# A change to a kernel

A Trainium2 kernel in raw Bass. Each change is traced through the code before it is run; then its result is given, and at the end why.

## The inputs

From the reference program:

~~~python
kernel_name = 'mk_adaln_d1_jaxref_r4_ee8f5a'
_drawn_inputs = setup_inputs
def setup_inputs(seed: int=0):
    np.random.seed(seed)
    _w = jnp.asarray
    def _L0_attn_setup():
        import jax, jax.numpy as jnp
        import numpy as np
        DIM = 256
        HEADS = 16
        HEAD_DIM = DIM // HEADS
        SCALE = float(HEAD_DIM ** (-0.25))
        ROPE_BASE = 10000.0
        def apply_rope(x):
            B, N, H, D = x.shape
            half = D // 2
            inv_freq = 1.0 / ROPE_BASE ** (jnp.arange(half, dtype=jnp.float32) / half)
            freqs = jnp.arange(N, dtype=jnp.float32)[:, None] * inv_freq[None, :]
            cos = jnp.cos(freqs)[None, :, None, :].astype(x.dtype)
            sin = jnp.sin(freqs)[None, :, None, :].astype(x.dtype)
            x1, x2 = (x[..., :half], x[..., half:])
            return jnp.concatenate([x1 * cos - x2 * sin, x1 * sin + x2 * cos], axis=-1)
        key = jax.random.key(seed)
        k1, k2, k3 = jax.random.split(key, 3)
        x = jax.random.normal(k1, (4, 1024, DIM), dtype=jnp.float32)
        w_qkv = jax.random.normal(k2, (DIM, 3 * DIM), dtype=jnp.float32) * 0.02
        w_out = jax.random.normal(k3, (DIM, DIM), dtype=jnp.float32) * 0.02
        return {'x': x, 'w_qkv': w_qkv, 'w_out': w_out}
    _L0_attn_in = _L0_attn_setup()
    def _L0_ffn_setup():
        import jax, jax.numpy as jnp
        import numpy as np
        B, S, D, H, E = (2, 512, 256, 1024, 8)
        key = jax.random.key(seed)
        k0, k1, k2, k3 = jax.random.split(key, 4)
        x = jax.random.normal(k0, (B, S, D), dtype=jnp.float32)
        router_w = jax.random.normal(k1, (E, D), dtype=jnp.float32) * 0.02
        w1 = jax.random.normal(k2, (E, D, H), dtype=jnp.float32) * 0.02
        w2 = jax.random.normal(k3, (E, H, D), dtype=jnp.float32) * 0.02
        return {'x': x, 'router_w': router_w, 'w1': w1, 'w2': w2}
    _L0_ffn_in = _L0_ffn_setup()
    _L0_c = _w((lambda *s: np.random.randn(*s).astype(np.float32) * 0.05)(8, 256))
    _L0_wmod = _w((lambda *s: np.random.randn(*s).astype(np.float32) * 0.05)(256, 6 * 256) * 256 ** (-0.5))
    _d = {'L0_attn_x': _L0_attn_in['x'], 'L0_attn_w_qkv': _L0_attn_in['w_qkv'], 'L0_attn_w_out': _L0_attn_in['w_out'], 'L0_ffn_router_w': _L0_ffn_in['router_w'], 'L0_ffn_w1': _L0_ffn_in['w1'], 'L0_ffn_w2': _L0_ffn_in['w2'], 'L0_c': _L0_c, 'L0_wmod': _L0_wmod}
    _x0 = _d['L0_attn_x']
    _d['L0_attn_x'] = jax.random.normal(jax.random.fold_in(jax.random.key(seed), 1), (8, 512, 256), dtype=_x0.dtype)
    del _x0
    return _d
def setup_inputs(seed=0):
    import zlib
    import numpy as np
    out = dict(_drawn_inputs(seed))
    spreads = {}
    factors = {'L0_attn_w_qkv': 8.0,
     'L0_attn_w_out': 8.0,
     'L0_ffn_router_w': 3.299,
     'L0_ffn_w1': 2.946,
     'L0_ffn_w2': 2.867,
     'L0_c': 2.839,
     'L0_wmod': 2.832}
    for name, (base, spread) in spreads.items():
        noise = np.random.default_rng([zlib.crc32(name.encode()), seed]).standard_normal(out[name].shape)
        drawn = base * np.exp(spread * noise) if base else spread * noise
        out[name] = jnp.asarray(drawn.astype(out[name].dtype))
    for name, factor in factors.items():
        out[name] = (out[name] * factor).astype(out[name].dtype)
    return out
~~~

## The kernel

This version passes the check below. Parts that the changes do not touch are left out, as marked.

~~~python
from contextlib import ExitStack
import numpy as np
import concourse.bass as bass
from concourse import mybir
ALU = mybir.AluOpType
ACT = mybir.ActivationFunctionType
AX_X = mybir.AxisListType.X
F32 = mybir.dt.float32
F16 = mybir.dt.float16
I32 = mybir.dt.int32
U32 = mybir.dt.uint32
P = 128
B, S, D = 8, 512, 256
NH, HD = 16, 16
E, H = 8, 1024
KT = D // P
MT = H // P
CPB = S // P
NC = B * CPB
T = B * S
VW = HD + 1
HG = 8
EW = KT * H
PIECE = 2 * EW // CPB
CUT = PIECE // 2
MAXB = (2 * T + E * (P - 1)) // P
UC = 8
TB = -(-MAXB // UC) * UC
# ... lines 29 to 32 left out
WS = 64.0
Q_SCALE = float(HD ** -0.25)
# ... lines 35 to 37 left out
ORDER_DVE = (("t1", 4), ("stats", 0), ("mv", 0), ("den", 3), ("xc", 0), ("at", 3), ("h", 0), ("sloq", 1),
             ("m1", 2), ("stl", 1), ("stats2", 4), ("mv2", 4), ("xc2", 4), ("wlo2", 1), ("rope", 0),
             ("kTs", 1), ("vlo", 0), ("h2", 4), ("wlo", 0), ("m0", 1), ("f", 0))
ORDER_POOL = (("x1", 4), ("rs", 0), ("slok", 1), ("hlo", 0), ("ml0", 2), ("alo", 3), ("rs2", 4), ("R", 0),
              ("ml1", 2), ("h2lo", 4))
ORDER_ACT = (("shi", 1), ("mh0", 2), ("ahi", 3), ("hhi", 0), ("h2Te", 5), ("sth", 1), ("hTe", 0), ("qTs", 1),
# ... lines 44 to 50 stand in the diff
        self.n = self.b * unroll + self.c
        self.p = self.c % 2
        self.pairs = self.b * (unroll // 2) + self.c // 2
    def slot(self, count):
        return self.c % count, self.b * (self.unroll // count) + self.c // count
    def back(self, k):
        return At(self.b, self.c - k, self.unroll)
    def inside(self, count):
        return not isinstance(self.n, int) or 0 <= self.n < count
def wait(eng, sem, value, most=None):
    if isinstance(value, int):
        if most is not None:
            value = min(value, most)
        if value <= 0:
            return
    eng.wait_ge(sem, value)
def adaln_block(nc, x, w_qkv, w_out, router_w, w1, w2, c_in, wmod, rope_cos, rope_sin, out):
    ctx = ExitStack()
    with ctx:
        def sb(name, shape, dt=F32):
# ... lines 71 to 82 stand in the diff
        before = sb("before", [P, P], F16)
        ones = sb("ones", [P, P], F16)
        consts = sb("consts", [P, 2])
        eps, minus_half = consts[:, 0:1], consts[:, 1:2]
        cos_t = sb("cos_t", [P, CPB, HD // 2])
        sin_t = sb("sin_t", [P, CPB, 2, HD // 2])
        wqhi = sb("wqhi", [P, KT, 3 * D], F16)
        wqlo = sb("wqlo", [P, KT, 3 * D], F16)
        wohi = sb("wohi", [P, KT, D], F16)
        wolo = sb("wolo", [P, KT, D], F16)
        rwhi = sb("rwhi", [P, KT, E], F16)
        rwlo = sb("rwlo", [P, KT, E], F16)
# ... lines 95 to 97 left out
        logits = sb("logits", [P, E, NC])
        xt = sb("xt", [P, 2 * CPB * D])
# ... lines 100 to 103 left out
        h16 = sb("h16", [P, 2, D], F16)
        hT = sb("hT", [P, 2, D], F16)
        ra = sb("ra", [P, 2 * D])
        rb = sb("rb", [P, 2 * D])
        h = rb[:, 0:D]
        feat = sb("feat", [P, 2 * D])
        v16 = sb("v16", [P, CPB, 2, NH, VW], F16)
        qst = sb("qst", [P, NH, 4, HD], F16)
        kst = sb("kst", [P, NH, 4, HD], F16)
        qstT = sb("qstT", [P, 8 * P], F16)
        kstT = sb("kstT", [P, 8 * P], F16)
        am = sb("am", [P, 2, 2, 4 * P])
        amhi = sb("amhi", [P, 2, 2, 4 * P], F16)
        amlo = sb("amlo", [P, 2, 2, 4 * P], F16)
        state = sb("state", [P, 2, 2, NH * VW], F16)
        den = sb("den", [P, 2, NH])
        attn = ra[:, 0:D]
        a16 = sb("a16", [P, 2, D], F16)
        aT = sb("aT", [P, 2, D], F16)
        x1 = sb("x1", [P, 2, D])
        h2 = sb("h2", [P, D])
        h2_16 = sb("h2_16", [P, 2, 2, D], F16)
        h2T = sb("h2T", [P, 2, D], F16)
# ... lines 127 to 129 left out
        small = feat[:, 0:14 * NC].rearrange("p (k i) -> p k i", k=14)
        slot_i = ra[:, 0:4 * NC].bitcast(I32).rearrange("p (u k i) -> p u k i", u=2, k=2)
        slot_f = ra[:, 4 * NC:8 * NC].rearrange("p (u k i) -> p u k i", u=2, k=2)
        w_q = wqlo[:, :, :].rearrange("p k n -> p (k n)").bitcast(F32)
        block_e, gidx, sidx, cwT = (w_q[:, i * TB:(i + 1) * TB] for i in range(4))
        block_e, gidx, sidx = (t.bitcast(I32) for t in (block_e, gidx, sidx))
        gi = sb("gi", [P, GB], U32)
# ... lines 137 to 143 stand in the diff
        x16 = qstT[:, :].rearrange("p (q n) -> p q n", q=2)
        yw = x1
        b_place = am[:, :, :, :].rearrange("p g o n -> p (g o n)")[:, 0:2 * 4 * P].rearrange(
            "p (w k i t) -> p w k i t", w=2, k=2, i=2)
        b_block = amhi[:, :, :, :].rearrange("p g o n -> p (g o n)").bitcast(F32)[:, 0:2 * 4 * TB].rearrange(
            "p (w k i j) -> p w k i j", w=2, k=2, i=2)
# ... lines 150 to 172 stand in the diff
                            " state sth stl ear sc0 m0 mh0 ml0 sc1 m1 mh1 ml1 pv0 pv1 den rec at ahi alo aT aTe pj"
                            " t1 x1 st2 mv2 ve2 rs2 xc2 h2 h2hi h2lo h2T h2Te lg lge whi wlo wlo2")
        s_x = [sem(f"s_x{c}") for c in range(CPB)]
        s_moda = sem("s_moda")
# ... lines 177 to 183 left out
        s_pool = sem("s_pool")
        s_dve = sem("s_dve")
        s_pe = sem("s_pe")
        s_act = sem("s_act")
# ... lines 188 to 194 stand in the diff
        out_rows = out.rearrange("b s d -> (b s) d")
        w1_v = w1.rearrange("e (k p) h -> p e k h", p=P)
        w2_v = w2.rearrange("e (m p) d -> p e m d", p=P)
        MOD = {k: i * D for i, k in enumerate(("sa", "ca", "ga", "sb", "cb", "gb"))}
        def x_slot(a):
            return xt[:, bass.ds((a.b % 2) * (CPB * D) + a.c * D, D)]
        def own(t, u):
            return t.rearrange("p (j u w) -> p j u w", u=2, w=VW)[64 * u:64 * u + 64, :, u, :]
        def steps_of(order, works):
            def step(a):
                for name, back in order:
                    m = a.back(back)
                    if m.inside(NC):
                        works[name](m)
            return step
        def steps_a(eng, step, after_first=None):
            for c in range(2 * CPB):
                step(At(0, c, CPB))
                if c == 0 and after_first:
                    after_first()
            with eng.Fori(2, B - 1) as b:
                for c in range(CPB):
                    step(At(b, c, CPB))
            for c in range(CPB + LAG_A):
                step(At(B - 1, c, CPB))
        def steps_b(eng, step):
            for c in range(2):
                step(At(0, c, 2))
            with eng.Fori(1, NC // 4 - 1) as b:
                for c in range(2):
                    step(At(b, c, 2))
            for c in range(2):
                step(At(NC // 4 - 1, c, 2))
        def steps_c(eng, step):
            for c in range(UC):
                step(At(0, c, UC))
            with eng.Fori(1, MAXB // UC) as b:
                for c in range(UC):
                    step(At(b, c, UC))
            for c in range(MAXB % UC + LAG_C):
                step(At(MAXB // UC, c, UC))
        class Chain:
            def __init__(self, eng, sem_):
                self.eng, self.sem, self.n = eng, sem_, 0
            def __call__(self, ins):
                self.n += 1
# ... lines 241 to 248 stand in the diff
            eng.sem_inc(s_carry, 1)
        POOL_CONST = 16
        ACT_EXP, ACT_W, ACT_EXP2 = 1, 4, 5
        MOD_BANK = (1, 5, 6)
        PE_T, PE_MOD_A, PE_MOD, PE_RANK, PE_TABLE = 1, 2, 3, 4, 5
        @block.vector
        def _(dve):
# ... lines 256 to 258 left out
            link(v.tensor_scalar(c_exp, c_exp, 1.0, None, ALU.add))
            link(v.reciprocal(c_exp, c_exp))
            link(v.tensor_tensor(c_silu, c_raw, c_exp, ALU.mult))
            marks["silu"] = link.n
            dve.wait_ge(s_pe, PE_T)
            link(v.tensor_copy(cT, bank[0][:, 0:KT * B].rearrange("p (k b) -> p k b", k=KT)))
            rw_ps = bank[0][:, KT * B:KT * (B + E)].rearrange("p (k e) -> p k e", k=KT)
            link(v.tensor_scalar(rwhi[:, :, :], rw_ps, WS, None, ALU.mult))
            link(v.scalar_tensor_tensor(out=rwlo[:, :, :], in0=rw_ps, scalar=WS, in1=rwhi[:, :, :],
                                        op0=ALU.mult, op1=ALU.subtract))
            marks["t"] = link.n
            def modulation(rows):
                for k, add in rows:
                    o = MOD[k]
                    src = bank[MOD_BANK[o // 512]][0:B, o % 512:o % 512 + D]
                    dst = mod_s[o // (4 * D)][:, o % (4 * D):o % (4 * D) + D]
                    if add is None:
                        link(v.tensor_scalar(gate_s, src, 0.0, 2.0, ALU.is_ge, ALU.mult))
                        link(v.tensor_copy(gate_a, src))
                        link(v.scalar_tensor_tensor(out=gate_a, in0=gate_a, scalar=-1.0, in1=gate_a,
                                                    op0=ALU.mult, op1=ALU.max))
                        link(v.tensor_scalar(gate_a, gate_a, GATE_MIN, None, ALU.max))
# ... lines 281 to 293 left out
            def stats(src, k, done):
                v.bn_stats(st[:, k, :], src).then_inc(a_[done], 1)
            def mean_var(m, k, ready, free, done):
                wait(dve, a_[ready], m.n + 1)
                wait(dve, a_[free], m.n)
                carry(dve)
                v.bn_aggr(mv[:, k, :], st[:, k, :]).then_inc(a_[done], 1)
            def centred(src, k, dst, rows, done):
                v.scalar_tensor_tensor(out=dst, in0=src, scalar=mv[:, k, 0:1], in1=rows[:, D:2 * D],
                                       op0=ALU.subtract, op1=ALU.mult).then_inc(a_[done], 1)
            def modulated(m, k, dst, rows, centre, ready, done):
                wait(dve, a_[centre], m.n + 1)
                wait(dve, a_[ready], m.n + 1)
                v.scalar_tensor_tensor(out=dst, in0=dst, scalar=rstd[:, k:k + 1], in1=rows[:, 0:D],
                                       op0=ALU.mult, op1=ALU.add).then_inc(a_[done], 1)
            def low(dst, src, high, done):
                v.tensor_tensor(dst, src, high, ALU.subtract).then_inc(a_[done], 1)
# ... lines 311 to 332 left out
            def rope(m):
# ... lines 334 to 342 left out
                for o in range(2):
                    last = v.tensor_tensor(rbv[:, :, o, :], qk[:, :, 1 - o, :],
                                           sin_t[:, m.c, o:o + 1, :].broadcast_to([P, 2 * NH, half_d]), ALU.mult)
                last.then_inc(a_["rope"], 1)
            def features(m):
                wait(dve, a_["exp"], m.n + 1)
                v.scalar_tensor_tensor(out=feat[:, :], in0=feat[:, :], scalar=1.0, in1=rb[:, :],
                                       op0=ALU.min, op1=ALU.add).then_inc(a_["f"], 1)
# ... lines 351 to 354 left out
            def k_copy(m):
                wait(dve, a_["Tk"], m.n + 1)
                wait(dve, a_["sc1"], m.n)
                v.tensor_copy(kstT[:, :], bank[6][:, :].bitcast(F16)).then_inc(a_["kTs"], 1)
            def mask(m, g):
                wait(dve, a_[f"sc{g}"], m.n + 1)
                wait(dve, a_[f"ml{g}"], m.n)
                for odd in range(2):
                    last = v.tensor_tensor(am[:, g, odd, :].rearrange("p (h t) -> p h t", t=P),
# ... lines 364 to 366 left out
                last.then_inc(a_[f"m{g}"], 1)
# ... lines 368 to 378 left out
            def quotient(m):
# ... lines 380 to 384 left out
                v.tensor_tensor(attn[:, :].rearrange("p (h d) -> p h d", d=HD), sums[:, :, 0:HD],
                                den[:, 1, :].rearrange("p (h u) -> p h u", u=1).broadcast_to([P, NH, HD]),
                                ALU.mult).then_inc(a_["at"], 1)
            def gated(m):
# ... lines 389 to 391 left out
                v.scalar_tensor_tensor(out=x1[:, m.p, :], in0=bank[2][:, 0:D], scalar=1.0 / WS,
                                       in1=mod_g[:, :], op0=ALU.mult, op1=ALU.mult).then_inc(a_["t1"], 1)
# ... lines 394 to 396 left out
            def second_centre(m):
                wait(dve, a_["mv2"], m.n + 1)
                wait(dve, a_["h2lo"], m.n)
                if m.c == 0:
# ... lines 401 to 410 stand in the diff
                "stats": first_stats, "mv": lambda m: mean_var(m, 0, "st", "h", "mv"), "xc": first_centre,
                "h": first_modulated, "vlo": v_low, "rope": rope, "f": features, "sloq": q_low, "kTs": k_copy,
                "m0": lambda m: mask(m, 0), "m1": lambda m: mask(m, 1), "stl": state_low,
# ... lines 414 to 416 left out
                "wlo": lambda m: weights_low(m, 0, "wlo"), "wlo2": lambda m: weights_low(m, 1, "wlo2")}))
            ec = [E, NC]
            def tile(k):
                return stage[:, :, :].rearrange("p q n -> p (q n)")[:, 256 * k:256 * (k + 1)]
            def full(k):
                return tile(k).rearrange("p (e i) -> p e i", e=E)
# ... lines 423 to 432 left out
            start, cnt, nblk, nblk_c, base = (small[:, k, 0:E] for k in range(9, 14))
# ... lines 434 to 441 left out
            link(v.tensor_reduce(rs, over_e(prob), AX_X, ALU.add))
# ... lines 443 to 496 left out
            for c in range(UC - 2, -1, -1):
                link(v.scalar_tensor_tensor(out=digits, in0=digits, scalar=float(E), in1=eight[:, :, c],
                                            op0=ALU.mult, op1=ALU.add))
            G = TB // UC
            link(v.tensor_copy(block_e[:, 0:G], digits))
            link(v.tensor_copy(block_e[:, G:2 * G - 1], eight[:, 0:-1, UC - 1]))
            link(v.tensor_scalar(block_e[:, G:2 * G - 1], block_e[:, G:2 * G - 1], 3 * UC, None,
# ... lines 504 to 506 left out
            def two_chunks(a):
                def slots_of(u, n):
                    return slot_f[:, u, :, bass.ds(2 * a.n, 2)].rearrange("p k (i u) -> p k i u", u=1)\
# ... lines 510 to 522 left out
            link(v.tensor_copy(cwT[:, :], table[:, 1, :]))
            link(v.tensor_scalar(tok, table[:, 0, :], -1.0, None, ALU.add))
            link(v.tensor_scalar(pad, table[:, 0, :], 0.0, float(NOWHERE + 1), ALU.is_equal, ALU.mult))
            link(v.tensor_scalar(gidx[:, :], tok, 0.0, None, ALU.max))
            link(v.tensor_tensor(sidx[:, :], tok, pad, ALU.add))
            def load_gi(m):
# ... lines 529 to 557 stand in the diff
                        h_ = slice(g * 512, g * 512 + 512)
                        v.tensor_tensor(glo[:, a.p, h_], g32[:, a.p, h_], ghi[:, a.p, h_], ALU.subtract)\
                            .then_inc(c_[done], 1)
            steps_c(dve, step_c)
        @block.gpsimd
        def _(pool):
# ... lines 564 to 568 left out
            link(g.memset(ident[:, :], 0.0))
# ... lines 570 to 574 left out
            for t in (ident, ident16):
# ... lines 576 to 580 left out
            link(g.iota(iota_i[:, :], pattern=[[1, P]], base=0, channel_multiplier=0))
            link(g.tensor_copy(iota_f[:, :], iota_i[:, :]))
            assert link.n == POOL_CONST, link.n
            link(g.iota(tile_i[:, :], pattern=[[P, NC]], base=0, channel_multiplier=0))
            link(g.tensor_copy(tile_f[:, :], tile_i[:, :]))
            link(g.iota(tile_i[:, :], pattern=[[P, NC]], base=1, channel_multiplier=1))
            link(g.tensor_copy(id1[:, :], tile_i[:, :]))
            link(g.iota(iota_i[:, 0:E], pattern=[[-1, E]], base=E, channel_multiplier=0))
            link(g.tensor_copy(rev[:, :], iota_i[:, 0:E]))
            def root(k, ready, mid, done, count):
                wait(pool, ready, count)
                g.tensor_tensor(var[:, k:k + 1], mv[:, k, 1:2], eps[:, :], ALU.add).then_inc(mid, 1)
                wait(pool, mid, count)
                g.tensor_tensor(rstd[:, k:k + 1], var[:, k:k + 1], minus_half[:, :], ALU.pow)\
                    .then_inc(done, 1)
# ... lines 596 to 606 left out
            def low(dst, src, high, done):
                g.tensor_tensor(dst, src, high, ALU.subtract).then_inc(a_[done], 1)
# ... lines 609 to 612 left out
            def h_low(m):
# ... lines 614 to 619 left out
            def k_low(m):
                wait(pool, a_["shi"], m.n + 1)
                f = feat[:, D:2 * D].rearrange("p (h u d) -> p h u d", h=NH, u=1)
                low(kst[:, :, 2:4, :], f.broadcast_to([P, NH, 2, HD]), kst[:, :, 0:2, :], "slok")
            def residual(m):
                wait(pool, a_["t1"], m.n + 1)
                g.tensor_tensor(x1[:, m.p, :], x1[:, m.p, :], x_slot(m), ALU.add).then_inc(a_["x1"], 1)
            def rotated(m):
                wait(pool, a_["rope"], m.n + 1)
                g.tensor_tensor(ra[:, :], ra[:, :], rb[:, :], ALU.add).then_inc(a_["R"], 1)
            steps_a(pool, steps_of(ORDER_POOL, {
                "rs": first_root, "hlo": h_low, "slok": k_low, "R": rotated, "ml0": lambda m: scores_low(m, 0),
# ... lines 632 to 634 left out
            def two_chunks(a):
                i = bass.ds(2 * a.n, 2)
                wait(pool, b_["block"], a.n + 1)
                wait(pool, b_["mm"], a.n - 1)
                for q, val in enumerate((id1[:, i].rearrange("p (k i) -> p k i", k=1).broadcast_to([P, 2, 2]),
                                         small[:, 5:7, i])):
                    last = g.tensor_tensor(b_rhs[:, a.p, :, :, q, :], b_block[:, a.p, :, :, :],
                                           val.rearrange("p k (i u) -> p k i u", u=1).broadcast_to([P, 2, 2, TB]),
                                           ALU.mult)
                last.then_inc(b_["rhs"], 1)
            steps_b(pool, two_chunks)
            pool.wait_ge(s_row[0], 16 * (NC // 2))
            pool.wait_ge(s_row[1], 16 * (NC // 2))
            pool.wait_ge(s_gb, 16)
            pool.wait_ge(s_out[0], 16 * (NC // 2))
# ... lines 650 to 663 stand in the diff
                    wait(pool, s_sc, 16 * m.n)
                    carry(pool)
# ... lines 666 to 674 stand in the diff
        def _(act):
            v = nc.scalar
            def copy(out_, in_, scale=1.0):
                return v.activation(out_, in_, ACT.Copy, scale=scale)
            act.wait_ge(s_ld["c"], 16)
            v.activation(c_exp, c_raw, ACT.Exp, scale=-1.0).then_inc(s_act, 1)
            act.wait_ge(s_ld["wq"], 16 * KT)
            for k in range(KT):
                copy(wqhi[:, k, :], wq_raw[k], WS).then_inc(s_act, 1)
            act.wait_ge(s_ld["wo"], 16)
            copy(wohi[:, :, :], wo_raw, WS).then_inc(s_act, 1)
            act.wait_ge(s_pool, POOL_CONST)
            def parts(t):
                return t.bitcast(F16).rearrange("p (q n) -> p q n", q=2)
            def earlier_done(m):
                prev = m.back(1)
                if prev.inside(NC) and prev.c > 0:
                    wait(act, a_["ear"], (CPB - 1) * prev.b + prev.c)
            def h_high(m):
                wait(act, a_["h"], m.n + 1)
                wait(act, a_["hT"], m.n)
                copy(h16[:, 0, :], h[:, :]).then_inc(a_["hhi"], 1)
            def h_copy(m):
                wait(act, a_["hT"], m.n + 1)
                wait(act, a_["v"], m.n)
                copy(hT[:, :, :], parts(bank[0][:, 0:D])).then_inc(a_["hTe"], 1)
            def v_high(m):
                wait(act, a_["v"], m.n + 1)
                wait(act, a_["pv1"], m.n - CPB + 1)
                copy(v16[:, m.c, 0, :, 0:HD], bank[2][:, 0:D].rearrange("p (h d) -> p h d", d=HD), 1.0 / WS)\
                    .then_inc(a_["vhi"], 1)
            def relu_exp(m):
# ... lines 707 to 710 left out
                v.activation(feat[:, :], ra[:, :], ACT.Exp).then_inc(a_["exp"], 1)
            def stack_high(m):
# ... lines 713 to 719 left out
                copy(kst[:, :, 0:2, :], f[:, 1].broadcast_to([P, NH, 2, HD])).then_inc(a_["shi"], 1)
            def q_copy(m):
# ... lines 722 to 724 left out
                copy(qstT[:, :], bank[3][:, :].bitcast(F16)).then_inc(a_["qTs"], 1)
            def scores_high(m, g):
                wait(act, a_[f"m{g}"], m.n + 1)
                wait(act, a_[f"pv{g}"], m.n)
                copy(amhi[:, g, :, :], am[:, g, :, :]).then_inc(a_[f"mh{g}"], 1)
            def state_high(m):
# ... lines 731 to 734 left out
                copy(own(state[:, m.p, 0, :], 0), own(bank[4][:, 0:NH * VW], 0))
                copy(own(state[:, m.p, 0, :], 1), own(bank[4][:, 0:NH * VW], 1)).then_inc(a_["sth"], 1)
            def attention_high(m):
                wait(act, a_["at"], m.n + 1)
                wait(act, a_["aT"], m.n)
                copy(a16[:, 0, :], attn[:, :]).then_inc(a_["ahi"], 1)
            def attention_copy(m):
                wait(act, a_["aT"], m.n + 1)
                wait(act, a_["pj"], m.n)
                copy(aT[:, :, :], parts(bank[0][:, 0:D])).then_inc(a_["aTe"], 1)
            def h2_high(m):
# ... lines 746 to 748 left out
                copy(h2_16[:, m.p, 0, :], h2[:, :]).then_inc(a_["h2hi"], 1)
            def h2_copy(m):
                wait(act, a_["h2T"], m.n + 1)
                wait(act, a_["lg"], m.n)
                copy(h2T[:, :, :], parts(bank[0][:, 0:D])).then_inc(a_["h2Te"], 1)
            def logits_out(m):
                wait(act, a_["lg"], m.n + 1)
                copy(logits[:, :, bass.ds(m.n, 1)], bank[0][:, 0:E].rearrange("p (e u) -> p e u", u=1), 1.0 / WS)\
# ... lines 757 to 764 stand in the diff
                "ahi": attention_high, "aTe": attention_copy, "h2hi": h2_high, "h2Te": h2_copy,
                "lge": logits_out, "whi": weights_high}))
            act.wait_ge(s_dve, marks["shift"])
# ... lines 768 to 782 stand in the diff
            t = nc.tensor
            def mm3(dst, xhi_, xlo_, whi, wlo, start=True, stop=True):
                t.matmul(dst, xhi_, whi, start=start, stop=False)
                t.matmul(dst, xhi_, wlo, start=False, stop=False)
                return t.matmul(dst, xlo_, whi, start=False, stop=stop)
# ... lines 788 to 790 left out
            for i, src in enumerate((c_silu, rw_raw)):
                for k in range(KT):
                    o = (i * KT + k) * B
                    last = t.transpose(bank[0][:, o:o + B], src[:, k * P:(k + 1) * P], ident[0:B, 0:B])
            last.then_inc(s_pe, 1)
            pe.wait_ge(s_dve, marks["t"])
            pe.wait_ge(s_ld["wmod"], 16 * KT * 3)
            for j in range(3):
                for k in range(KT):
                    last = t.matmul(bank[MOD_BANK[j]][0:B, :], cT[:, k, :], wmod_raw[k][j],
                                    start=(k == 0), stop=(k == KT - 1))
                if j != 1:
                    last.then_inc(s_pe, 1)
            pe.wait_ge(s_dve, marks["wo"])
            def scores(m, g):
# ... lines 806 to 811 left out
                for h_ in range(HG * g, HG * g + HG):
                    j, odd = h_ // 2, h_ % 2
                    rows = slice(64 * odd, 64 * odd + 64)
                    cols = slice(j * P, j * P + P)
                    o = (j % 4) * P
                    last = t.matmul(bank[5 + odd][:, o:o + P], kstT[rows, cols], qstT[rows, cols],
                                    start=True, stop=True)
                last.then_inc(a_[f"sc{g}"], 1)
            def earlier(m):
# ... lines 821 to 824 left out
                for j in range(NH // 2):
                    two = slice(2 * j * VW, (2 * j + 2) * VW)
                    for i in range(2):
                        last = t.matmul(bank[7][:, two], qstT[:, j * P:(j + 1) * P], state[:, 1 - m.p, i, two],
                                        start=(j == i == 0), stop=False, skip_group_check=True)
                last.then_inc(a_["ear"], 1)
            def attend(m, g):
# ... lines 832 to 834 left out
                for h_ in range(HG * g, HG * g + HG):
                    o = bank[7][:, h_ * VW:(h_ + 1) * VW]
                    q = slice(h_ // 2 % 4 * P, (h_ // 2 % 4 + 1) * P)
                    hi, lo = amhi[:, g, h_ % 2, q], amlo[:, g, h_ % 2, q]
# ... lines 839 to 841 left out
                    last = t.matmul(o, lo, vhi, start=False, stop=True, skip_group_check=True)
                last.then_inc(a_[f"pv{g}"], 1)
            def transpose_parts(dst, src, n=2 * KT):
                for j in range(n):
                    last = t.transpose(dst[:, :].bitcast(F16)[:, j * P:(j + 1) * P], src[:, j * P:(j + 1) * P],
                                       ident16[:, :])
                return last
# ... lines 849 to 852 left out
            def product(dst, xT_, whi, wlo, n):
                for k in range(KT):
                    c_k = slice(k * P, (k + 1) * P)
                    last = mm3(dst, xT_[:, 0, c_k], xT_[:, 1, c_k], whi[:, k, n], wlo[:, k, n],
# ... lines 857 to 868 left out
            def v_product(m):
                bank_free(m, ("t1", -4), ("vlo", -1))
                product(bank[2][:, 0:D], hT, wqhi, wqlo, slice(2 * D, 3 * D)).then_inc(a_["v"], 1)
            def qk_product(m):
                wait(pe, a_["hTe"], m.n + 1)
                wait(pe, a_["rope"], m.n)
                product(bank[1][:, :], hT, wqhi, wqlo, slice(0, 2 * D)).then_inc(a_["qk"], 1)
# ... lines 876 to 883 left out
            def state_product(m):
# ... lines 885 to 889 left out
                for j in range(NH // 2):
# ... lines 891 to 893 left out
                    for i in range(2):
                        last = t.matmul(o, k_, v16[:, m.c, i, two, :].rearrange("p h w -> p (h w)"),
                                        start=(m.c == j == i == 0), stop=(i == 1), skip_group_check=True)
                last.then_inc(a_["state"], 1)
# ... lines 898 to 901 left out
            def projection(m):
                wait(pe, a_["aTe"], m.n + 1)
                bank_free(m, ("vlo", 3), ("t1", -1))
                product(bank[2][:, 0:D], aT, wohi, wolo, slice(0, D)).then_inc(a_["pj"], 1)
# ... lines 906 to 909 left out
            def router(m):
                wait(pe, a_["h2Te"], m.n + 1)
                bank_free(m, ("aTe", 2))
                product(bank[0][:, 0:E], h2T, rwhi, rwlo, slice(0, E)).then_inc(a_["lg"], 1)
# ... lines 914 to 918 left out
            flat = stage[:, :, :].rearrange("p q n -> p (q n)")
            sel = flat[:, 5 * 256:5 * 256 + 128].bitcast(F16)
            pe.wait_ge(s_dve, marks["sel"])
            t.matmul(bank[1][:, 0:E * NC], before[:, :], sel, start=True, stop=True)
            t.matmul(bank[2][:, 0:E * NC], ones[:, :], sel, start=True, stop=True).then_inc(s_pe, 1)
            def two_chunks(a):
                wait(pe, b_["place"], a.n + 1)
                wait(pe, b_["rhs"], a.n + 1)
                for j in range(4):
                    k, i = j // 2, j % 2
                    last = t.matmul(bank[7][:, 0:2 * TB], b_place[:, a.p, k, i, :],
# ... lines 930 to 932 left out
                last.then_inc(b_["mm"], 1)
            steps_b(pe, two_chunks)
            pe.wait_ge(b_["mm"], NC // 2)
            pe.sem_inc(s_pe, 1)
            def xT(m):
# ... lines 938 to 944 stand in the diff
            xT(At(0, 0, UC))
            expert = {}
            def step_c(a):
                if a.c == 0 and a.inside(MAXB):
                    digits = pe.value_load(block_e[0:1, bass.ds(a.b, 1)], min_val=0, max_val=E ** (UC + 1) - 1)
                    for c in (*range(UC), -1):
                        expert[c] = digits % E
                        digits = digits // E
                if a.back(-1).inside(MAXB):
                    xT(a.back(-1))
                if a.inside(MAXB):
                    e = expert[a.c]
                    wait(pe, c_["xTe"], a.n + 1)
# ... lines 958 to 989 stand in the diff
            def load_x(a):
                wait(sp, a_["h"], a.n - CPB + 1)
                carry(sp)
                sp.dma_start(x_slot(a), x_rows[bass.ds(a.n * P, P), :]).then_inc(s_x[a.c], 16)
            def load_mod(dst, b, lo, done):
                sp.dma_start(dst[:, :], mod_d[bass.ds(b, 1), lo * D:lo * D + dst.shape[1]].broadcast_to(
                    [P, dst.shape[1]])).then_inc(done, 16)
            def load_piece(a):
                wait(sp, a_["wlo2"], a.n - 1)
                if a.c < KT:
                    src = w1_v[:, bass.ds(a.b, 1), a.c, :].rearrange("p e h -> p (e h)")
                    dst = stage[:, a.p, :]
                else:
                    q = MT // 2
                    src = w2_v[:, bass.ds(a.b, 1), (a.c - KT) * q:(a.c - KT + 1) * q, :].rearrange(
                        "p e m d -> p (e m) d")
                    dst = stage[:, a.p, :].rearrange("p (m d) -> p m d", m=q)
                carry(sp)
                sp.dma_start(dst, src).then_inc(s_w[a.p], 16)
            sp.dma_start(c_raw, c_in).then_inc(s_ld["c"], 16)
            for k in range(KT):
                for j in range(3):
                    sp.dma_start(wmod_raw[k][j], wmod[k * P:(k + 1) * P, 512 * j:512 * j + 512])\
                        .then_inc(s_ld["wmod"], 16)
            sp.dma_start(rw_raw, router_w).then_inc(s_ld["rw"], 16)
            load_x(At(0, 0, CPB))
            load_x(At(0, 1, CPB))
            for k in range(KT):
                sp.dma_start(wq_raw[k], w_qkv[k * P:(k + 1) * P, :]).then_inc(s_ld["wq"], 16)
            sp.dma_start(cos_t[:, :, :], rope_cos).then_inc(s_ld["cos"], 16)
            sp.dma_start(sin_t[:, :, :, :], rope_sin).then_inc(s_ld["sin"], 16)
            sp.dma_start(wo_raw, w_out.rearrange("(k p) n -> p k n", p=P)).then_inc(s_ld["wo"], 16)
            sp.wait_ge(s_dve, marks["mod_a"])
            sp.dma_start(mod_d[:, 0:2 * D], mod_s[0][:, 0:2 * D]).then_inc(s_ms, 16)
# ... lines 1024 to 1026 left out
            def rest_of_modulation():
                sp.wait_ge(s_dve, marks["mod"])
                sp.dma_start(mod_d[:, 2 * D:4 * D], mod_s[0][:, 2 * D:4 * D]).then_inc(s_ms, 16)
                sp.dma_start(mod_d[:, 4 * D:6 * D], mod_s[1]).then_inc(s_ms, 16)
# ... lines 1031 to 1033 left out
                sp.dma_start(rows_d.rearrange("(b s) n -> b s n", b=B)[:, :, D:2 * D],
                             mod_d[:, MOD["gb"]:MOD["gb"] + D].rearrange("b (u d) -> b u d", u=1)
                             .broadcast_to([B, S, D])).then_inc(s_gb, 16)
            def step(a):
# ... lines 1038 to 1041 left out
                if m.inside(NC):
                    wait(sp, a_["x1"], m.n + 1)
                    carry(sp)
                    sp.dma_start(out_rows[bass.ds(m.n * P, P), :], x1[:, m.p, :]).then_inc(s_out[m.p], 16)
# ... lines 1046 to 1066 left out
def rope_tables():
# ... lines 1068 to 1070 left out
    scale = np.float32(Q_SCALE / WS)
# ... lines 1072 to 1075 left out
def kernel(**inputs):
# ... lines 1077 to 1081 left out
    args = [nc.dram_tensor(name, a.shape, mybir.dt.from_np(a.dtype), kind="ExternalInput").ap()
            for name, a in arrays.items()]
    args.append(nc.dram_tensor("out_dram", (B, S, D), F32, kind="ExternalOutput").ap())
# ... lines 1085 to 1087 left out
~~~

## The check

Each version is built for the chip and then run in the instruction-level simulator with its race detector on. The run must end, and the outputs must be finite and agree with the reference within bounds. A version can fail by a data race, a semaphore race, a deadlock, NaN or inf, wrong values, a read of memory that it has not written, or a refusal by the build. The simulator fills memory that was never written with NaN and refuses most reads of bytes that still belong to an earlier tile.

## Change 1, to the kernel above

~~~diff
--- before.py
+++ after.py
@@ -44,7 +44,8 @@
              ("mh1", 2), ("whi", 0), ("vhi", 0), ("aTe", 3), ("exp", 0), ("h2hi", 4), ("lge", 5))
 LAG_C = 2
 NOWHERE = 2 * T
-GB = 4
+GB = 8
+AHEAD = 5
 class At:
     def __init__(self, b, c, unroll):
         self.unroll, self.b, self.c = unroll, b + c // unroll, c % unroll
@@ -71,12 +72,15 @@
             return ctx.enter_context(nc.sbuf_tensor(name, shape, dt))
         def sem(name):
             return ctx.enter_context(nc.semaphore(name))
-        bank = [ctx.enter_context(nc.psum_tensor(f"bank{i}", [P, 512], F32)) for i in range(8)]
+        bank = [ctx.enter_context(nc.psum_tensor(f"bank{i}", [P, 512], F32)) for i in range(3)]
+        hidden = [ctx.enter_context(nc.psum_tensor(f"hidden{g}", [P, 2, 512], F32)) for g in range(2)]
+        bank += [hidden[g][:, i, :] for g in range(2) for i in range(2)]
+        bank.append(ctx.enter_context(nc.psum_tensor("bank7", [P, 512], F32)))
         mod_d = nc.dram_tensor("mod_rows", (B, 6 * D), F32, kind="Internal").ap()
         rows_d = nc.dram_tensor("ffn_rows", (T, 2 * D), F32, kind="Internal").ap()
         w1s = [[[sb(f"w1{part}_k{k}_{g}", [P, E * CUT], F16) for g in range(2)] for k in range(KT)]
                for part in ("hi", "lo")]
-        w2s = [[sb(f"w2{part}_{j}", [P, E * CUT], F16) for j in range(MT // 2)] for part in ("hi", "lo")]
+        w2s = [sb(f"w2_{j}", [P, E * 2 * CUT], F16) for j in range(MT // 2)]
         stage = sb("stage", [P, 2, PIECE])
         ident16 = sb("ident16", [P, P], F16)
         causal = sb("causal", [P, P])
@@ -137,7 +141,10 @@
         si = sb("si", [P, GB], U32)
         def halves(t):
             return t.rearrange("p (q n) -> p q n", q=2)
-        xg = xt[:, :].rearrange("p (q n) -> p q n", q=GB)
+        xg = [t[:, q * 2 * D:(q + 1) * 2 * D] for t in (xt, stage[:, :, :].rearrange("p q n -> p (q n)"))
+              for q in range(GB // 2)]
+        h_low = (feat[:, :], rb[:, :])
+        y_low, y_sum = ra[:, 0:D], ra[:, D:2 * D]
         g32 = am[:, :, :, :].rearrange("p g o n -> p g (o n)")
         ghi = halves(amhi[:, :, :, :].rearrange("p g o n -> p (g o n)"))
         glo = halves(amlo[:, :, :, :].rearrange("p g o n -> p (g o n)"))
@@ -150,23 +157,23 @@
         b_rhs = xt[:, 0:2 * 8 * TB].rearrange("p (w k i q j) -> p w k i q j", w=2, k=2, i=2, q=2)
         w_ones = rb[:, 0:E * NC]
         rev = sb("rev", [P, E])
-        def late(t):
-            return t[:, E // 2 * CUT:E * CUT].bitcast(F32)
-        wmod_raw = [[late(w2s[0][(k * 3 + j) // 2])[:, (k * 3 + j) % 2 * 512:(k * 3 + j) % 2 * 512 + 512]
-                     for j in range(3)] for k in range(KT)]
-        wq_raw = [late(t)[:, 0:3 * D] for t in (w2s[0][3], w2s[1][0])]
-        wo_raw = late(w2s[1][1])[:, 0:KT * D].rearrange("p (k n) -> p k n", k=KT)
-        rw_raw = late(w2s[1][1])[0:E, 512:512 + D]
-        c_raw = late(w2s[1][1])[0:B, 768:768 + D]
-        c_exp = late(w2s[1][2])[0:B, 0:D]
-        c_silu = late(w2s[1][2])[0:B, D:2 * D]
-        cT = late(w2s[1][2])[:, 512:512 + KT * B].rearrange("p (k b) -> p k b", k=KT)
-        ident = late(w2s[1][2])[:, 640:640 + P]
-        iota_i = late(w2s[1][2])[:, 768:768 + P].bitcast(I32)
-        tile_i = late(w2s[1][2])[:, 896:896 + NC].bitcast(I32)
-        mod_s = (late(w2s[1][3])[0:B, 0:4 * D], late(w1s[1][0][0])[0:B, 0:2 * D])
-        gate_s = late(w1s[1][0][0])[0:B, 512:512 + D]
-        gate_a = late(w1s[1][0][0])[0:B, 768:768 + D]
+        def late(t, lo, n, rows=P):
+            half = t.shape[1] // 2
+            return t[:, half:2 * half].bitcast(F32)[0:rows, lo:lo + n]
+        wmod_raw = [[late(w2s[(k * 3 + j) // 4], (k * 3 + j) % 4 * 512, 512) for j in range(3)] for k in range(KT)]
+        wq_raw = [late(w2s[1], 1024, 3 * D), late(w2s[2], 0, 3 * D)]
+        wo_raw = late(w2s[2], 768, KT * D).rearrange("p (k n) -> p k n", k=KT)
+        rw_raw = late(w2s[2], 1280, D, E)
+        c_raw = late(w2s[2], 1536, D, B)
+        c_exp = late(w2s[2], 1792, D, B)
+        c_silu = late(w2s[1], 1792, D, B)
+        mod_s = (late(w2s[3], 0, 4 * D, B), late(w1s[1][0][0], 0, 2 * D, B))
+        ident = late(w2s[3], 1024, P)
+        iota_i = late(w2s[3], 1152, P).bitcast(I32)
+        tile_i = late(w2s[3], 1280, NC).bitcast(I32)
+        cT = late(w2s[3], 1312, KT * B).rearrange("p (k b) -> p k b", k=KT)
+        gate_s = late(w1s[1][0][0], 512, D, B)
+        gate_a = late(w1s[1][0][0], 768, D, B)
         def counters(prefix, names):
             return {k: sem(prefix + k) for k in names.split()}
         a_ = counters("a_", "st mv ve rs xc h hhi hlo hT hTe v vhi vlo qk rope R exp f shi sloq slok Tq qTs Tk kTs"
@@ -188,7 +195,7 @@
         s_ms = sem("s_ms")
         b_ = counters("b_", "block place rhs mm")
         s_carry = sem("s_carry")
-        c_ = counters("c_", "gi xT xTe hA hB gA gB glA glB y yw")
+        c_ = counters("c_", "gi xT xTe hA hB lA lB sA sB gA gB glA glB y yl ys yw")
         s_g = [sem(f"s_g{q}") for q in range(GB)]
         s_sc = sem("s_sc")
         x_rows = x.rearrange("b s d -> (b s) d")
@@ -241,8 +248,16 @@
                 ins.then_inc(self.sem, 1)
                 self.eng.wait_ge(self.sem, self.n)
         def piece(a, part, half):
-            t = w1s[part][a.c][half] if a.c < KT else w2s[part][2 * (a.c - KT) + half]
-            return t[:, bass.ds(a.b * CUT, CUT)]
+            if a.c < KT:
+                return w1s[part][a.c][half][:, bass.ds(a.b * CUT, CUT)].rearrange("p (m n) -> p m n", m=2)
+            return w2s[2 * (a.c - KT) + half][:, bass.ds(a.b * 2 * CUT, 2 * CUT)].rearrange(
+                "p (m q n) -> p m q n", m=2, q=2)[:, :, part, :]
+        def staged(a, half):
+            return stage[:, a.p, half * CUT:(half + 1) * CUT].rearrange("p (m n) -> p m n", m=2)
+        def quarters(g):
+            return hidden[g][:, :, :].rearrange("p i (m q n) -> p (i m) q n", m=2, q=2)
+        def four(t):
+            return t.rearrange("p (m n) -> p m n", m=4)
         block = ctx.enter_context(nc.Block())
         marks = {}
         def carry(eng):
@@ -401,10 +416,9 @@
                     wait(dve, s_modb, 16 * (m.b + 1))
                 centred(x1[:, m.p, :], 1, h2[:, :], mod_b, "xc2")
             def weights_low(m, half, done):
-                cols = slice(half * PIECE // 2, (half + 1) * PIECE // 2)
                 wait(dve, a_["whi"], m.n + 1)
                 carry(dve)
-                v.scalar_tensor_tensor(out=piece(m, 1, half), in0=stage[:, m.p, cols], scalar=WS,
+                v.scalar_tensor_tensor(out=piece(m, 1, half), in0=staged(m, half), scalar=WS,
                                        in1=piece(m, 0, half), op0=ALU.mult, op1=ALU.subtract)\
                     .then_inc(a_[done], 1)
             steps_a(dve, steps_of(ORDER_DVE, {
@@ -529,29 +543,36 @@
                 q, used = m.slot(GB)
                 wait(dve, s_g[q], 16 * used)
                 v.tensor_copy(gi[:, q:q + 1], gidx[:, bass.ds(m.n, 1)]).then_inc(c_["gi"], 1)
-            for c in range(3):
+            for c in range(AHEAD):
                 load_gi(At(0, c, UC))
             dve.wait_ge(c_["xT"], 1)
             v.tensor_copy(x16[:, 0, :], bank[0][:, 0:D].bitcast(F16)).then_inc(c_["xTe"], 1)
             def step_c(a):
                 m = a.back(2)
                 if m.inside(MAXB):
+                    wait(dve, c_["yl"], m.n + 1)
+                    v.tensor_tensor(y_sum, bank[1 + m.p][:, 0:D], y_low, ALU.add).then_inc(c_["ys"], 1)
                     wait(dve, s_sc, 16 * (m.n - 1))
                     q = m.c % GB
                     v.tensor_copy(si[:, q:q + 1], sidx[:, bass.ds(m.n, 1)])
-                    wait(dve, c_["y"], m.n + 1)
-                    v.scalar_tensor_tensor(out=yw[:, m.p, :], in0=bank[1 + m.p][:, 0:D],
-                                           scalar=cwT[:, bass.ds(m.n, 1)], in1=xg[:, q, D:2 * D],
-                                           op0=ALU.mult, op1=ALU.mult).then_inc(c_["yw"], 1)
-                m = a.back(-3)
+                if a.back(-AHEAD).inside(MAXB):
+                    load_gi(a.back(-AHEAD))
                 if m.inside(MAXB):
-                    load_gi(m)
+                    wait(dve, c_["ys"], m.n + 1)
+                    v.scalar_tensor_tensor(out=yw[:, m.p, :], in0=y_sum, scalar=cwT[:, bass.ds(m.n, 1)],
+                                           in1=xg[q][:, D:2 * D], op0=ALU.mult, op1=ALU.mult)\
+                        .then_inc(c_["yw"], 1)
                 m = a.back(-1)
                 if m.inside(MAXB):
                     wait(dve, c_["xT"], m.n + 1)
                     wait(dve, c_["hB"], m.n - 1)
                     v.tensor_copy(x16[:, m.p, :], bank[7 * m.p][:, 0:D].bitcast(F16)).then_inc(c_["xTe"], 1)
                 if a.inside(MAXB):
+                    for g, ready, done in ((0, "lA", "sA"), (1, "lB", "sB")):
+                        wait(dve, c_[ready], a.n + 1)
+                        dst = g32[:, a.p, g * 512:g * 512 + 512]
+                        v.tensor_tensor(four(dst), quarters(g)[:, :, 0, :], four(h_low[g]), ALU.add)\
+                            .then_inc(c_[done], 1)
                     for g, ready, done in ((0, "gA", "glA"), (1, "gB", "glB")):
                         wait(dve, c_[ready], a.n + 1)
                         wait(dve, c_["y"], a.n - 1)
@@ -650,14 +671,17 @@
             pool.wait_ge(s_out[1], 16 * (NC // 2))
             def gather(m):
                 wait(pool, c_["gi"], m.n + 1)
-                wait(pool, c_["yw"], m.n - 3)
+                wait(pool, c_["yw"], m.n - GB + 1)
                 carry(pool)
                 q = m.c % GB
-                g.indirect_dma_start(xg[:, q, :], None, rows_d,
+                g.indirect_dma_start(xg[q], None, rows_d,
                                      bass.IndirectOffsetOnAxis(ap=gi[:, q:q + 1], axis=0)).then_inc(s_g[q], 16)
-            gather(At(0, 0, UC))
-            gather(At(0, 1, UC))
+            for c in range(AHEAD):
+                gather(At(0, c, UC))
             def step_c(a):
+                m = a.back(-AHEAD)
+                if m.inside(MAXB):
+                    gather(m)
                 m = a.back(2)
                 if m.inside(MAXB):
                     wait(pool, c_["yw"], m.n + 1)
@@ -666,9 +690,6 @@
                     g.indirect_dma_start(out_rows, bass.IndirectOffsetOnAxis(ap=si[:, m.c % GB:m.c % GB + 1], axis=0),
                                          yw[:, m.p, :], None, bounds_check=T - 1, oob_is_err=False,
                                          compute_op=ALU.add).then_inc(s_sc, 16)
-                m = a.back(-2)
-                if m.inside(MAXB):
-                    gather(m)
             steps_c(pool, step_c)
             pool.wait_ge(s_sc, 16 * MAXB)
         @block.scalar
@@ -757,8 +778,8 @@
                     .then_inc(a_["lge"], 1)
             def weights_high(m):
                 wait(act, s_w[m.p], 16 * (m.pairs + 1))
-                copy(piece(m, 0, 0), stage[:, m.p, 0:CUT], WS)
-                copy(piece(m, 0, 1), stage[:, m.p, CUT:PIECE], WS).then_inc(a_["whi"], 1)
+                copy(piece(m, 0, 0), staged(m, 0), WS)
+                copy(piece(m, 0, 1), staged(m, 1), WS).then_inc(a_["whi"], 1)
             steps_a(act, steps_of(ORDER_ACT, {
                 "hhi": h_high, "hTe": h_copy, "vhi": v_high, "exp": relu_exp, "shi": stack_high, "qTs": q_copy,
                 "mh0": lambda m: scores_high(m, 0), "mh1": lambda m: scores_high(m, 1), "sth": state_high,
@@ -768,15 +789,23 @@
             flat = stage[:, :, :].rearrange("p q n -> p (q n)")
             v.activation(flat[:, 0:256], flat[:, 256:512], ACT.Exp).then_inc(s_act, 1)
             def step_c(a):
+                m = a.back(2)
+                if m.inside(MAXB):
+                    wait(act, c_["y"], m.n + 1)
+                    wait(act, c_["yw"], m.n)
+                    copy(y_low, bank[1 + m.p][:, D:2 * D]).then_inc(c_["yl"], 1)
                 if a.inside(MAXB):
-                    for g, ready, done, freed in ((0, "hA", "gA", "glA"), (1, "hB", "gB", "glB")):
-                        src = bank[3 + 2 * a.p + g][:, :]
+                    for g, ready, freed, done in ((0, "hA", "sA", "lA"), (1, "hB", "sB", "lB")):
+                        wait(act, c_[ready], a.n + 1)
+                        wait(act, c_[freed], a.n)
+                        copy(four(h_low[g]), quarters(g)[:, :, 1, :]).then_inc(c_[done], 1)
+                    for g, ready, done in ((0, "sA", "gA"), (1, "sB", "gB")):
                         h_ = slice(g * 512, g * 512 + 512)
                         wait(act, c_[ready], a.n + 1)
-                        wait(act, c_[freed], a.n - 1)
-                        v.activation(g32[:, a.p, h_], src, ACT.Gelu, scale=1.0 / WS)
                         wait(act, c_["y"], a.n - 1)
-                        v.activation(ghi[:, a.p, h_], src, ACT.Gelu, scale=1.0 / WS).then_inc(c_[done], 1)
+                        v.activation(ghi[:, a.p, h_], g32[:, a.p, h_], ACT.Gelu, scale=1.0 / WS)
+                        v.activation(g32[:, a.p, h_], g32[:, a.p, h_], ACT.Gelu, scale=1.0 / WS)\
+                            .then_inc(c_[done], 1)
             steps_c(act, step_c)
         @block.tensor
         def _(pe):
@@ -938,7 +967,7 @@
                 q, used = m.slot(GB)
                 wait(pe, s_g[q], 16 * (used + 1))
                 wait(pe, c_["xTe"], m.n - 1)
-                transpose_parts(bank[7 * m.p], xg[:, q, 0:D].bitcast(F16)).then_inc(c_["xT"], 1)
+                transpose_parts(bank[7 * m.p], xg[q][:, 0:D].bitcast(F16)).then_inc(c_["xT"], 1)
             pe.wait_ge(s_dve, marks["block_e"])
             pe.wait_ge(a_["whi"], NC)
             pe.wait_ge(a_["wlo2"], NC)
@@ -958,32 +987,32 @@
                     for mt in range(MT):
                         g, q = mt // 4, mt % 4
                         if q == 0:
-                            wait(pe, c_["gA" if g == 0 else "gB"], a.n - 1)
-                        dst = bank[3 + 2 * a.p + g][:, q * P:(q + 1) * P]
+                            wait(pe, c_["sA" if g == 0 else "sB"], a.n)
+                        dst = hidden[g][:, q // 2, q % 2 * 2 * P:(q % 2 + 1) * 2 * P]
                         for k in range(KT):
                             w_ = bass.ds(e * CUT + q * P, P)
-                            c_k = slice(k * P, (k + 1) * P)
-                            last = mm3w(dst, w1s[0][k][g][:, w_], w1s[1][k][g][:, w_], x16[:, a.p, c_k], x16[:, a.p, D:2 * D][:, c_k],
-                                        start=(k == 0), stop=(k == KT - 1))
+                            both = x16[:, a.p, :].rearrange("p (q n) -> p q n", q=2)[:, :, k * P:(k + 1) * P]
+                            t.matmul(dst.rearrange("p (q n) -> p q n", q=2), w1s[0][k][g][:, w_], both,
+                                     start=(k == 0), stop=False)
+                            last = t.matmul(dst[:, P:2 * P], w1s[1][k][g][:, w_], both[:, 0, :],
+                                            start=False, stop=(k == KT - 1))
                         if q == 3:
                             last.then_inc(c_["hA" if g == 0 else "hB"], 1)
                 m = a.back(1)
                 if m.inside(MAXB):
                     e = expert[a.c - 1]
+                    y = bank[1 + m.p]
                     wait(pe, c_["yw"], m.n - 1)
                     for mt in range(MT):
                         if mt % 4 == 0:
                             wait(pe, c_["glA" if mt == 0 else "glB"], m.n + 1)
-                        w_ = bass.ds(e * CUT + mt % 2 * D, D)
+                        w_ = e * 2 * CUT + mt % 2 * 2 * D
                         c_m = slice(mt * P, (mt + 1) * P)
-                        last = mm3(bank[1 + m.p][:, 0:D], ghi[:, m.p, c_m], glo[:, m.p, c_m],
-                                   w2s[0][mt // 2][:, w_], w2s[1][mt // 2][:, w_],
-                                   start=(mt == 0), stop=(mt == MT - 1))
+                        t.matmul(y[:, :], ghi[:, m.p, c_m], w2s[mt // 2][:, bass.ds(w_, 2 * D)],
+                                 start=(mt == 0), stop=False)
+                        last = t.matmul(y[:, D:2 * D], glo[:, m.p, c_m], w2s[mt // 2][:, bass.ds(w_, D)],
+                                        start=False, stop=(mt == MT - 1))
                     last.then_inc(c_["y"], 1)
-            def mm3w(dst, whi, wlo, xhi_, xlo_, start, stop):
-                t.matmul(dst, whi, xhi_, start=start, stop=False)
-                t.matmul(dst, whi, xlo_, start=False, stop=False)
-                return t.matmul(dst, wlo, xhi_, start=False, stop=stop)
             steps_c(pe, step_c)
         @block.sync
         def _(sp):
~~~

### Trace

1. Hunks in order.
   - `GB = 8`, `AHEAD = 5`.
   - PSUM becomes three single banks, `hidden[0]` and `hidden[1]` of two banks each, and `bank7`. `w2s` becomes four tiles holding hi and lo interleaved.
   - `xg` is eight slots over `xt` and `stage`. `h_low` aliases `feat` and `rb`; `y_low` and `y_sum` alias `ra`.
   - `late` and all raw setup tiles move.
   - Counters `lA lB sA sB yl ys` are added.
   - `piece`, `staged`, `quarters` and `four` reshape the weight writes and hidden reads.
   - DVE, Pool, ACT and PE phase C steps are rewritten.

2. Space and sizes. `CUT` is 512 and `PIECE` is 1024. Old `w2s` was 8 x 4096 fp16 (64 KiB); new is 4 x 8192 fp16 (64 KiB). `gi` and `si` grow by 32 bytes in all. PSUM is 3 + 4 + 1 = 8 banks, with `bank[3..6]` now slices of `hidden`. Uses such as `bank[6][:, :].bitcast(F16)` slice an AP in the same way. Closed.

3. Do the moved setup tiles overlap? `late` of a `w2s` tile has 2048 fp32.
   - `w2s[0]`: four `wmod` blocks, 0..2048.
   - `w2s[1]`: `wmod` 0..1024, `wq_raw[0]` 1024..1792, `c_silu` 1792..2048.
   - `w2s[2]`: 0..768, 768..1280, 1280..1536, 1536..1792, 1792..2048.
   - `w2s[3]`: 0..1024, 1024..1152, 1152..1280, 1280..1312, 1312..1328.
   - `w1s[1][0][0]`: 512 + 256 + 256 = 1024.

   Nothing overlaps.

4. Are they overwritten too early? Second halves belong to experts 4 to 7, so the first overwrite is at chunk 18 or 19. ACT now writes some tiles that only DVE wrote before. By then `h_high` has waited on `a_["h"]` from DVE. That modulation depends on Pool's `rs`, issued after Pool's chained setup, and on modulation rows that passed through `mod_d`. PE's setup reads precede products that ACT has waited on. SP's own wait on `s_ms` falls in lines left out. The printed chain gives no early overwrite.

5. Weight layout. For w2, `piece` takes 1024 columns per expert as (m=2, q=2, n=256), writing part q; `staged` is [P,2,256], so shapes agree. PE reads `w_ = e * 2 * CUT + mt % 2 * 2 * D`, where 512 columns are hi then lo. Then `y[0:D]` is ghi·hi, and `y[D:2D]` is ghi·lo plus glo·hi. DVE sums both halves. All three old products are present.

6. Hidden layout. `both` is [P,2,128] of x hi and x lo. `dst[0:P]` gets whi·xhi; `dst[P:2P]` gets whi·xlo plus wlo·xhi. For q=3, `dst` is bank index 1, columns 256..512. `quarters` orders (i m), so its entry 3 is the same place. DVE adds one PSUM input and one SBUF input, which the Trainium skill's PSUM page allows. The value reaching Gelu is the old sum with scale 1/WS.

7. Accumulation bits: does start on a wider region hurt? The Trainium skill states that `first_mm` clears bits over the whole bank but leaves data. q=0 is complete before q=1 starts in the same bank, and within a group the full-width start sets bits for both halves before the narrow add. In `y` the start covers 512 columns. Arithmetic closes. `stop=True` falls only on the narrow half, with no `skip_group_check`. No printed line shows whether the builder checks such a group, so this remains a risk and gives no failure by itself.

8. Hidden reuse. PE waits `sA >= a.n` before q=0; `sA` follows DVE's read, and that read followed `lA`, ACT's read. At a=5, PE needs five sums, chunks 0..4. ACT reads a bank pair before DVE does, so the two never collide there. `hidden[1]` is other banks. `h_low[g]` is rewritten only after `sA >= a.n`. Closed by those waits.

9. `g32` and ACT in place. DVE writes `g32[a.p]`; ACT reads it into `ghi`, then replaces it. Could the second activation damage the first's input? The Trainium skill says ScalarE is strict FIFO, and the first likely streams its reads ahead, but no wait orders the second's write after them. No dependent value is read back: both read DVE's sum. Before DVE rewrites the slot at a, `yl` for a-2 implies `y`, which implies `glB` of a-2, so the old reader is done. `ghi` is guarded by `y >= a.n - 1`.

10. `y` path. ACT waits `y >= m+1` and `yw >= m`, and copies `bank[1+m.p][D:2D]`. DVE waits `yl`, adds, then waits `ys` before the scaled multiply. The next `y_low` write waits for `yw`, so `ys` has read it. PE refills the bank after `yw >= m-1`, which covers chunk m-2. `si` is copied before `yw` increments, so the scatter sees it.

11. Gathers over `stage`. Is routing data still in `stage` when slot 4 lands? Gather 4 waits `gi >= 5`; those copies follow chained `gidx` and `sidx` on DVE, so DVE's stage tiles are finished. `sel` and ACT's Exp were waited on in that chain. `xt` slots follow the table product. `feat` and `rb` are first written by ACT after `hA`, later still.

12. Slot reuse. Gather m waits `yw >= m-7`, so chunk m-8 is finished: m=8 waits 1. `gi` rewriting waits `s_g[q] >= 16*used`. Loop: `MAXB` is 71; b runs 1..7, and the last a=63 looks ahead to 68. The tail a=64, 65 takes 69 and 70, and a=66 is outside.

13. Cycle? At step 10 Pool wants `gi` for 15, which DVE issues after `yl` of 8 and `s_sc` for scatters 0..6. Scatter 6 was issued at Pool step 8. PE's `y` of 8 sits in PE step 9 and needs `glB` of 8, DVE step 8. Each dependence points to an earlier step or earlier in the same step, so none closes.

14. Names. Pool's local `def h_low(m)` shadows the tuple only inside Pool's block; ACT and DVE see the tuple. `g32` keeps the indexing already in use.

15. No certain fault emerged. The riskiest new access is the PSUM read of `hidden[g]` by two engines between PE fills; it is closed by `wait(pe, c_["sA" ...], a.n)` with `lA` before `sA`. The open group form of step 7 is the residual doubt. A pass is forecast.

Verdict before the run: it passes the check (chance of passing: 77 in 100).

### Result

The version passed the check. It also gave the right result on a Trainium2 chip.

## Why change 1 passed

A near version failed with a data race:

~~~text
RaceCondition: Single-core race (core 0)
READ(ra) without proper synchronization with prior op WRITE(ra) which is DVE instruction #986, but this READ is only synchronized with DVE instructions through #982.
Prior Instruction I-1552 : DVE TensorTensor wait:S[c_yl]>=1 out=[dt.float32@ra_set+256:[[512, 128], [1, 256]]] in=[dt.float32@bank1_set:[[512, 128], [1, 256]], dt.float32@ra_set:[[512, 128], [1, 256]]] op=AluOpType.add 
[cut]
~~~

From that version to this one:

~~~diff
--- before.py
+++ after.py
@@ -196,5 +196,5 @@
         b_ = counters("b_", "block place rhs mm")
         s_carry = sem("s_carry")
-        c_ = counters("c_", "gi xT xTe hA hB lA lB sA sB gA gB glA glB y yl yw")
+        c_ = counters("c_", "gi xT xTe hA hB lA lB sA sB gA gB glA glB y yl ys yw")
         s_g = [sem(f"s_g{q}") for q in range(GB)]
         s_sc = sem("s_sc")
@@ -551,15 +551,16 @@
                 m = a.back(2)
                 if m.inside(MAXB):
+                    wait(dve, c_["yl"], m.n + 1)
+                    v.tensor_tensor(y_sum, bank[1 + m.p][:, 0:D], y_low, ALU.add).then_inc(c_["ys"], 1)
                     wait(dve, s_sc, 16 * (m.n - 1))
                     q = m.c % GB
                     v.tensor_copy(si[:, q:q + 1], sidx[:, bass.ds(m.n, 1)])
-                    wait(dve, c_["yl"], m.n + 1)
-                    v.tensor_tensor(y_sum, bank[1 + m.p][:, 0:D], y_low, ALU.add)
+                if a.back(-AHEAD).inside(MAXB):
+                    load_gi(a.back(-AHEAD))
+                if m.inside(MAXB):
+                    wait(dve, c_["ys"], m.n + 1)
                     v.scalar_tensor_tensor(out=yw[:, m.p, :], in0=y_sum, scalar=cwT[:, bass.ds(m.n, 1)],
                                            in1=xg[q][:, D:2 * D], op0=ALU.mult, op1=ALU.mult)\
                         .then_inc(c_["yw"], 1)
-                m = a.back(-AHEAD)
-                if m.inside(MAXB):
-                    load_gi(m)
                 m = a.back(-1)
                 if m.inside(MAXB):
~~~

The easiest place to break was the DVE-to-DVE hand-over through `y_sum`, which is `ra[:, D:2 * D]`. The add writes it, and the `scalar_tensor_tensor` that forms `yw` reads it on the same engine. The Trainium skill's VectorE page states that program order does not make a same-engine read-after-write safe and that a semaphore does.

This version increments `ys` on the add, `.then_inc(c_["ys"], 1)`, and waits `wait(dve, c_["ys"], m.n + 1)` before the multiply. The `si` copy and `load_gi` stand between the two.

The near version had the same add without an increment, and the multiply followed with no wait. Its message names the write: I-1552, a DVE TensorTensor add waiting on `c_yl`, with output at `ra_set+256`, one input from `bank1_set` and one from `ra_set`. That is the `y_sum` add for an even chunk. The reader's line is cut, but it is READ(ra), ordered only through DVE instruction #982 while the write is #986. The only read of `y_sum` in the phase C code is the `scalar_tensor_tensor` with `in0=y_sum`, so that is the reader.

Other hand-overs hold by `yl` (ACT to DVE), `yw` (the next `y_low` write), `sA`/`sB` (hidden banks, `h_low`) and `yw >= m.n - GB + 1` (gather slots), among others.

The trace in hindsight. Step 10 decided it: "then waits `ys` before the scaled multiply" is the ordering whose absence raced in the near version.

Step 8 holds: for one g, DVE's sum follows `lA` or `lB`, so the two engines do not meet in one bank pair. ACT's copy of `hidden[1]` may overlap DVE's sum of `hidden[0]`, and the separate banks, which the step adds, keep those apart.

Step 7's doubt, a full-width `start=True` with `stop` on the narrow half, is settled for the build and simulator by the pass. Step 4 is false in one detail: "the first overwrite is at chunk 18 or 19" fits the `w2s` tiles, but the second half of `w1s[1][0][0]` is first overwritten at chunk 16, by DVE's `wlo`. The change leaves that tile's layout and its writer as they were, so nothing broke there. The step also rested partly on left-out lines around SP's wait on `s_ms`.

To carry over. When one DVE operation is split into two through an SBUF temporary, check that the first increments a semaphore and that the second waits for it, since queue order on VectorE does not order the read after the write.
